# A change to a kernel

A Trainium2 kernel in Tile. Each change is traced through the code before it is run; then its result is given, and at the end why.

## The inputs

From the reference program:

~~~python
kernel_name = 'mk_xattn_seq_d2_seqx_r4_93c8c7'
~~~

The reference program's inputs, by name, type and shape:

~~~text
x: float32 [4, 512, 320]
ctx_768: float32 [4, 1601, 192]
L0_xattn_n1_g: float32 [320]
L0_xattn_n1_b: float32 [320]
L0_xattn_q1: float32 [320, 320]
L0_xattn_k1: float32 [320, 320]
L0_xattn_v1: float32 [320, 320]
L0_xattn_o1_w: float32 [320, 320]
L0_xattn_o1_b: float32 [320]
L0_xattn_n2_g: float32 [320]
L0_xattn_n2_b: float32 [320]
L0_xattn_q2: float32 [320, 320]
L0_xattn_k2: float32 [192, 320]
L0_xattn_v2: float32 [192, 320]
L0_xattn_o2_w: float32 [320, 320]
L0_xattn_o2_b: float32 [320]
L0_xattn_n3_g: float32 [320]
L0_xattn_n3_b: float32 [320]
L0_xattn_ff_w1: float32 [320, 2560]
L0_xattn_ff_b1: float32 [2560]
L0_xattn_ff_w2: float32 [1280, 320]
L0_xattn_ff_b2: float32 [320]
L1_xattn_n1_g: float32 [320]
L1_xattn_n1_b: float32 [320]
L1_xattn_q1: float32 [320, 320]
L1_xattn_k1: float32 [320, 320]
L1_xattn_v1: float32 [320, 320]
L1_xattn_o1_w: float32 [320, 320]
L1_xattn_o1_b: float32 [320]
L1_xattn_n2_g: float32 [320]
L1_xattn_n2_b: float32 [320]
L1_xattn_q2: float32 [320, 320]
L1_xattn_k2: float32 [192, 320]
L1_xattn_v2: float32 [192, 320]
L1_xattn_o2_w: float32 [320, 320]
L1_xattn_o2_b: float32 [320]
L1_xattn_n3_g: float32 [320]
L1_xattn_n3_b: float32 [320]
L1_xattn_ff_w1: float32 [320, 2560]
L1_xattn_ff_b1: float32 [2560]
L1_xattn_ff_w2: float32 [1280, 320]
L1_xattn_ff_b2: float32 [320]
~~~

## The kernel

This version passes the check below. Parts that the changes do not touch are left out, as marked.

~~~python
from collections import deque
from contextlib import ExitStack
import concourse.bass as bass
import concourse.tile as tile
from concourse import mybir
from concourse.masks import make_identity
from concourse._compat import with_exitstack
F32 = mybir.dt.float32
F32R = mybir.dt.float32r
I32 = mybir.dt.int32
AF = mybir.ActivationFunctionType
ALU = mybir.AluOpType
AX = mybir.AxisListType
PSUM = bass.MemoryType.PSUM
B, N, D = 4, 512, 320
# ... lines 16 to 20 left out
P = 128
NQ = N // P
# ... lines 23 to 50 left out
def slices(n, k):
    out, at = [], 0
    for i in range(k):
        w = n // k + (i < n % k)
        out.append((at, w))
# ... lines 56 to 59 left out
def kernel_body(ctx: ExitStack, tc: tile.TileContext, x, context, ws, out):
    nc = tc.nc
    dma = nc.sync.dma_start
    const = ctx.enter_context(tc.tile_pool(name="const", bufs=1))
    wpool = ctx.enter_context(tc.tile_pool(name="weights", bufs=1))
    one = ctx.enter_context(tc.tile_pool(name="one", bufs=1))
    two = ctx.enter_context(tc.tile_pool(name="two", bufs=2))
    three = ctx.enter_context(tc.tile_pool(name="three", bufs=3))
    shared = ctx.enter_context(tc.tile_pool(name="shared", bufs=1))
    prs = ctx.enter_context(tc.tile_pool(name="prs", bufs=9))
# ... lines 70 to 72 left out
    ident = const.tile([P, P], F32, name="ident")
    make_identity(nc, ident)
# ... lines 75 to 82 left out
    nmax = [const.tile([P, HG, 3, NQ], F32, name=f"nmax{i}") for i in range(2)]
# ... lines 84 to 88 left out
    fill = prs.tile([P, N], F32, tag="pr", name="fill")
    nc.vector.memset(fill, 1.0)
    room = {"turn": 0, "first": 0}
    def take_rooms(l):
# ... lines 93 to 103 left out
        room["in"] = [part(2 * CTX).rearrange("p (c d) -> p c d", d=CTX) for _ in range(2)]
        room["turned"] = [part(2 * CTX).rearrange("p (k w) -> p k w", k=KB) for _ in range(2)]
# ... lines 106 to 115 left out
    xs = [const.tile([P, NQ, D], F32, name=f"x{b}") for b in range(B)]
    loaded = {}
    def load_x(b):
        src = x[b].rearrange("(c p) d -> p c d", p=P)
        def part(t):
            dma(out=xs[b][:, t], in_=src[:, t])
            loaded[b] = clock["round"] if t == NQ - 1 else 1 << 30
        return [lambda t=t: part(t) for t in range(NQ)]
# ... lines 124 to 136 left out
    def now(fs):
        for f in fs:
            f()
# ... lines 140 to 151 left out
    def load_bias(l, i):
        if i > 2:
            l, i = l + 1, i - 3
        if l < L:
            load_row(brow[(3 * l + i) % 2], ws[l][("o1_b", "o2_b", "ff_b2")[i]])
# ... lines 157 to 202 left out
    def load_first(l, cols):
        n = 2 * FF // 5
        return [
# ... lines 206 to 209 left out
            for k, at, _ in FK
            for c in (i * n for i in cols)
        ]
    class Unit:
        def __init__(self, l, kind, b, g):
            self.l, self.kind, self.b, self.g = l, kind, b, g
            self.cross = kind == "cross"
            self.rows_of = None
            self.nkeys = S2 if self.cross else N
# ... lines 219 to 221 left out
            self.open = 4 if self.cross else 2
# ... lines 223 to 228 left out
            self.steps = 2 * self.nch if kind != "ff" else 2 * NHC + NQ
# ... lines 230 to 235 left out
        def kT(self):
            return kbuf[(1, 0, 2)[self.m % 3] if self.cross else 2 * (self.m % 4 == 3)]
        @property
        def q(self):
            if not self.cross and self.m % 4 == 3:
                return kbuf[2][:, N : 3 * N].rearrange("p (e n) -> p e n", e=2)
            return qbuf[3 if self.early else self.m % 3 if self.cross else self.m % 4]
        def queries(self, rows, e, t=None):
            if not self.cross:
                return self.q[rows, e, :] if t is None else self.q[rows, e, t * P : (t + 1) * P]
            q = self.q.rearrange("p d n -> p (d n)").rearrange("p (i d n) -> p d i n", i=2, d=2)
            return q[rows, e] if t is None else q[rows, e, t // 2, t % 2 * P : (t % 2 + 1) * P]
        def places(self):
            if self.cross:
# ... lines 250 to 253 left out
        def is_free(self, what):
            owned = self.cross or self.m % 4 == 3
# ... lines 256 to 260 left out
    units = []
    for l in range(L):
        for kind in ("self", "cross"):
            for b in range(B):
                for g in range(G):
                    units.append(Unit(l, kind, b, g))
        for b in range(B):
            units.append(Unit(l, "ff", b, 0))
    at = 0
    for i, u in enumerate(units):
# ... lines 271 to 273 left out
    attn = [u for u in units if u.kind != "ff"]
    for i, u in enumerate(attn):
        u.n = i
        u.before = attn[i - 1] if i else None
        u.m = (i % (2 * B * G)) % (B * G)
        u.early = u.cross and u.m == 0
        u.k0 = 0 if u.cross or u.m % 4 == 3 else u.m % 4 * N
# ... lines 281 to 284 left out
    chains = {n: deque() for n in ("divide", "project", "norm", "scale", "context", "early", "proj", "values")}
    clock = {"round": 0, "credit": 0.0, "lights": 0, "tiles": None, "ff": False}
    ALIKE = ("project", "early", "proj", "values")
    LIGHT = 0.01
    stage = [0] * B
    start = {"on": True}
# ... lines 291 to 295 left out
    def bank(name):
        i = min(range(NB), key=lambda i: bank_free[i])
        assert bank_free[i] < HELD, name
        t = psum.tile([P, 512], F32, tag=f"bank{i}", name=name)
        bank_of[id(t)] = [i, t, bank_free[i], 0.0]
        bank_free[i] = HELD
        return t
# ... lines 303 to 306 left out
    def busy(engine, us, *tiles):
        expect[engine] = max([expect[engine]] + [bank_of[id(t)][3] + 0.05 for t in tiles]) + us
        for t in tiles:
            bank_free[bank_of[id(t)][0]] = expect[engine] + 0.09
    def warm(n):
        ps = bank("wps")
        for _ in range(n):
            nc.tensor.matmul(ps[:, : 4 * P], lhsT=ident, rhs=fill, start=True, stop=True)
        written(0.86 * n, ps)
        busy("act", 0.0, ps)
    def yes():
        return True
    def add(chain, cost, f, due, ready=yes, soon=yes):
        chains[chain].append((cost if isinstance(cost, tuple) else (cost,), due, ready, soon, f))
    def late_by(n):
        if clock["tiles"] is None or sum(chains[n][0][0]) < 0.1:
            return 0
        return 0 if (n in ALIKE) == clock["tiles"] else 3
    def pick():
        heads = [
            (q[0][1] + late_by(n), n)
            for n, q in chains.items()
            if q and q[0][2]() and q[0][3]() and (q[0][0][0] != LIGHT or clock["lights"])
        ]
        return min(heads)[1] if heads else None
    def run(chain):
        costs, _, ready, _, f = chains[chain].popleft()
        assert ready(), chain
        f()
        clock["credit"] -= sum(costs)
    def pace():
        todo = []
        for q in chains.values():
            due = 1 << 30
            for costs, d, *_ in reversed(q):
                due = min(due, d)
                todo.append((due, sum(costs)))
        most = total = 0.0
        for due, cost in sorted(todo):
            total += cost
            most = max(most, total / max(1, due - clock["round"]))
        return most
    def next_cost():
        name = pick()
        return None if name is None else sum(chains[name][0][0])
    def tick():
        clock["round"] += 1
        clock["credit"] = max(-2.0, min(4.0, clock["credit"] + pace()))
    def steps(beside, lights=1):
        tick()
        clock["lights"] = lights
        clock["tiles"] = True if beside is None else None
        done = 0
        while True:
            name = pick()
            if name is None:
                break
            cost = sum(chains[name][0][0])
            if cost >= 0.1:
                share = (2.2, 1.1) if beside else (9.0, 9.0) if beside is False else (0.5, 0.75, 1.5)
                least = cost * share[done] if done < len(share) else 3.0
                if clock["credit"] < (3.0 if beside is False else least):
                    break
                done += 1
                if clock["tiles"] is not None:
                    clock["tiles"] = name in ALIKE
            run(name)
            if cost == LIGHT:
                clock["lights"] -= 1
        clock["tiles"] = None
        carry()
    def until(test, name):
# ... lines 379 to 401 stand in the diff
    readers = []
    def may_overwrite():
        return len(readers) < 2 or readers[-2]()
    def add_norm(l, b, i, put, done, due):
        xb = xs[b]
        s = {}
        alone = i == 2 and b > 0 or i == 0
        def stats(t):
            if t == 0:
                hn_used.append(b)
                s["mv"] = two.tile([P, NQ, 2], F32, tag="mv", name="mv")
            st = three.tile([P, 6], F32, tag="st6", name="st6")
            nc.vector.bn_stats(st, xb[:, t, :])
            nc.vector.bn_aggr(s["mv"][:, t, :], st)
# ... lines 416 to 425 stand in the diff
                s["turned"] = one.tile([P, DB, NQ, SLOT], F32, tag="hturned", name="hturned")
            s["hn"] = one.tile([P, D], F32, tag="hn", name="hn")
            (nc.vector if alone else nc.gpsimd).tensor_scalar(
                s["hn"], xb[:, t, :], s["mv"][:, t, 0:1], s["rstd"][:, t : t + 1], ALU.subtract, ALU.mult,
            )
            if alone:
                busy("dve", 0.4)
            s["round"] = clock["round"]
        def blocks(t):
            nc.vector.transpose(s["turned"][:, :, t, :], s["hn"])
            busy("dve", 0.45)
            s["round"] = clock["round"]
        def place():
            s["hT"] = two.tile([P, 3, N], F32, tag="hT", name="hT")
            readers.append(done)
        def move(part, band):
            k, k0, n, to = part
            dma(
                out=s["hT"][to : to + n, k, band * P : (band + 1) * P],
                in_=s["turned"][band * SLOT : (band + 1) * SLOT, k0 : k0 + n // SLOT].rearrange("p k t w -> p k (t w)"),
            )
            if band == P // SLOT - 1:
                moved[k] = clock["round"]
            left[0] -= 1
            if not left[0]:
                hn_used.remove(b)
        def spread():
            place()
            for part in parts:
                for band in range(P // SLOT):
                    bands.append((clock["round"] + 1, lambda part=part, band=band: move(part, band)))
        def affine(k, n):
            nc.gpsimd.tensor_scalar(
                s["hT"][:n, k], s["hT"][:n, k], lng[i][:n, k : k + 1], lnb[i][:n, k : k + 1], ALU.mult, ALU.add,
            )
            s["scaled"] = clock["round"]
        def biased(t):
            nc.gpsimd.tensor_tensor(xb[:, t, :], xb[:, t, :], brow[(3 * l + i) % 2], ALU.add)
        def plain(t):
            if t == 0:
# ... lines 466 to 472 stand in the diff
                )
            if start["on"]:
                busy("dve", 0.45)
            s["round"] = clock["round"]
        def turn(k, at, n):
# ... lines 478 to 485 stand in the diff
            src = ps[:n].rearrange("p (t i w) -> p t i w", t=NQ, w=SLOT)
            if start["on"] and k == 1:
                nc.vector.tensor_scalar(to, src, lng[i][:n, k : k + 1], lnb[i][:n, k : k + 1], ALU.mult, ALU.add)
            else:
# ... lines 490 to 496 stand in the diff
        ahead = 0 if first or i == 2 and b else EARLIER
        parts = [(0, 0, P, 0), (1, 4, 96, 0), (2, 7, 96, 0)]
        if i == 2:
            parts = [(0, 0, P, 0), (1, 4, P, 0), (2, 8, REST, 0), (2, 8, REST, REST)]
        sooner = 4 if first and not start["on"] else 0
        left, moved = [len(parts) * P // SLOT], {}
        def later(n, key="round"):
            return lambda: clock["round"] >= s[key] + n
        def together(f):
            return [lambda ts=ts: [f(t) for t in ts] for ts in (((0, 1), (2, 3)) if i == 2 and b else ((0,), (1,), (2,), (3,)))]
        for t, f in enumerate(together(stats)):
            add(
                "norm", LIGHT, f, due - ahead - 22 - sooner + t,
                (lambda: stage[b] == 3 * l + i and not hn_used and b in loaded) if t == 0 else yes,
                (lambda: b == 0 or clock["round"] >= loaded[b] + 5) if t == 0 else yes,
            )
        for step in range(2):
            add(
                "norm", 0.0 if step else LIGHT, lambda step=step: root(step), due - ahead - 18 - sooner + step, yes,
                (lambda: clock["round"] > s["round"]) if step else yes,
            )
        if first:
            for t in range(NQ):
                add("norm", LIGHT if start["on"] else 0.0, lambda t=t: plain(t), due - 13 - sooner + t, yes, later(1))
            for k, at, n in HK:
                add(
                    "norm", 0.58, lambda k=k, at=at, n=n: turn(k, at, n), due - 6 + 2 * k,
                    may_overwrite if k == 0 else yes, later(1 if k or start["on"] else 4),
                )
            return
        if alone:
            for t, f in enumerate(together(lambda t: (normalise(t), blocks(t)))):
                add("norm", LIGHT, f, due - ahead - 13 + t, yes, yes if t else later(1))
        else:
            for t in range(NQ):
                add("norm", 0.0, lambda t=t: normalise(t), due - ahead - 17 + 3 * t, yes, later(1))
                add("norm", LIGHT, lambda t=t: blocks(t), due - ahead - 15 + 3 * t, yes, later(2))
        add("norm", 0.0, spread, due - ahead - 6, may_overwrite, later(1))
        def there(k):
            return lambda: k in moved and (k < 2 or not left[0])
        def landed(k):
            return lambda: clock["round"] >= moved[k] + LANDS[i == 2 and b > 0] and clock["round"] > s.get("scaled", 0)
        for k, n in enumerate((P, P, P) if i == 2 else (P, 96, 96)):
            add("scale", 0.0, lambda k=k, n=n: affine(k, n), due - 6 + k, there(k), landed(k))
        add("scale", 0.0, lambda: put(s["hT"]), due - 2, yes, later(1, "scaled"))
        for t in range(NQ):
            add(
                "scale", 0.0, lambda t=t: (biased(t), s.update(scaled=clock["round"])), due - 2 + t, yes,
                later(1, "scaled"),
            )
    def until_normed(test):
        while not test():
            if chains["scale"] and chains["scale"][0][2]():
                run("scale")
            elif bands:
                bands.popleft()[1]()
            else:
                run("norm")
    CGRP = [(c0, min(2, NC2 - c0)) for c0 in range(0, NC2, 2)]
    ctx_in = {}
    def load_context(b, i):
# ... lines 558 to 575 left out
    def add_turned(b, due, gap):
        s = {}
        def turn(i):
            c0, n = CGRP[i]
            t, _ = ctx_in.pop((b, i))
            s[i] = room["turned"][i % 2]
            for c in range(n):
                nc.vector.transpose(s[i][:, :, c * 32 : (c + 1) * 32], t[:, c, :])
                busy("dve", 0.3)
# ... lines 585 to 590 left out
        for i in range(len(CGRP)):
            at = due - gap * (len(CGRP) - i)
            add("context", LIGHT, lambda i=i: turn(i), at, yes, lambda i=i: clock["round"] >= ctx_in[b, i][1] + 4)
            add("context", 0.0, lambda i=i: save(i), at + 1, yes, lambda: clock["round"] >= s["round"] + 1)
    def add_context(b, put, due, free):
        s = {}
        def load(k):
            if k == 0:
                s["cT"] = room["context"][b % 2]
            for i, (at, w) in enumerate(BANDS):
                dma(
                    out=s["cT"][:, k, at : at + w],
                    in_=saved[b][i * 32 : (i + 1) * 32, k * 3 : (k + 1) * 3, :w],
                )
            s["round"] = clock["round"]
        def later(n):
            return lambda: clock["round"] >= s["round"] + n
        for k in range(2):
            add("context", 0.0, lambda k=k: load(k), due - 14 + 2 * k, free if k == 0 else yes, later(2) if k else yes)
        add("context", 0.0, lambda: put(s), due - 2, yes, later(5))
    def lead(u):
        if u.i == 0:
            return 0
        return units[u.i - (AHEAD - 1 if u.early else 2 if u.m == 0 else 1)].start
# ... lines 615 to 620 left out
    def carry():
        room = 4
        for _, what, u in sorted(movers):
# ... lines 624 to 638 left out
    def add_proj(u):
        chain = "early" if u.early else "proj"
        due = lead(u) - (9 if u.cross else 24)
        keys_due = due - 10 if u.cross else due
        first = units[u.i - u.g]
        if u.g == 0:
            def done_with(v):
                return v.made["kv"] == G and v.vmade[1] == v.nch
            if u.cross and not u.early:
                def free():
                    return u.b < 2 or done_with(units[u.i - 2 * G])
# ... lines 650 to 653 left out
            def hold():
                until_normed(lambda: "h" in u.own)
                u.hT = u.own["h"]
                if not u.cross:
                    u.kvT = u.own["h"]
            if u.cross:
                add(chain, 0.0, hold_context, keys_due - 2, yes, lambda: "kv" in u.own)
            else:
                add(chain, 0.0, hold, due - 4, yes, lambda: "h" in u.own)
        def staged(w):
            users.append(u)
            return two.tile([P, 2 * N], F32, tag="halves", name="halves")[:, : 2 * w].rearrange("p (d n) -> p d n", d=2)
        def move(of, pairs, may, gap=0):
            def f():
                pending[of] -= 1
                u.moving[of] = clock["round"]
                for to, src in pairs():
                    queue = nc.sync
                    if start["on"]:
                        queue = (nc.sync, nc.scalar)[room["first"] % 2]
                        room["first"] += 1
                    queue.dma_start(out=to.bitcast(F32), in_=src)
                u.open -= 1
                if not u.open:
                    u.when = -9 if start["on"] else clock["round"]
            pending[of] += 1
            u.moves[of].append((f, may, gap))
            u.moving[of] = clock["round"]
            if (u.i, of, u) not in movers:
                movers.append((u.i, of, u))
        def staging_free():
            return len(users) < 2 or not users[-2].moves["q"] and (start["on"] or clock["round"] >= users[-2].moving["q"] + 4)
# ... lines 686 to 691 left out
        def both(part):
            w = N // 2
            at = part * w
            ps = bank("qkps")
            written(1.4, ps)
            busy("act", 0.4, ps)
            for k, _, n in HK:
# ... lines 699 to 728 left out
        def queries():
            w = N // 2
            ps = bank("qps")
            written(1.41, ps)
            busy("act", 0.33, ps)
            for k, _, n in HK:
# ... lines 735 to 752 left out
        def keys_of_context(part):
            at, w = KCUT[part]
            ps = bank("kps")
# ... lines 756 to 780 left out
        if not u.cross:
            for part in range(2):
                add(chain, (0.46,) * 3, lambda part=part: both(part), due - 2 + 2 * part, lambda part=part: part or staging_free())
        else:
            for part, (_, w) in enumerate(KCUT):
                add(
                    chain, 0.05 + w * 8 / 2400, lambda part=part: keys_of_context(part),
                    keys_due - 2 * (len(KCUT) - 1 - part), lambda part=part: part or keys_free(),
                )
            if u.g == 0:
                add(chain, 0.0, hold, due - (6 if u.g == 0 and not u.early else 4), yes, lambda: "h" in u.own)
            add(chain, (0.477,) * 3, queries, due - (4 if u.g == 0 and not u.early else 2), staging_free)
    def taken(to, part, ps, us):
        if False:
            nc.vector.tensor_copy(to, part)
            busy("dve", us, ps)
        else:
            nc.scalar.copy(to, part)
            busy("act", us, ps)
    def add_values(u):
        parts_k = CK if u.cross else HK
        wv = wv2 if u.cross else wv1
        def values(i, c):
            h0, h1 = PARTS[i]
            w = (h1 - h0) * DH
            ps = bank("vps")
# ... lines 807 to 809 left out
            for k, _, n in parts_k:
# ... lines 811 to 820 left out
        for i, g in enumerate((0, 2)):
            user = attn[u.n - (4, 1)[i]] if u.n else None
            w = (PARTS[i][1] - PARTS[i][0]) * DH
            def free(c, user=user):
                return u.kvT is not None and (user is None or user.valued > min(c, user.nch - 1))
            for c in range(u.nch):
                add(
                    "values", 0.05 + w / 600 * len(parts_k), lambda i=i, c=c: values(i, c),
                    units[u.i + g].start + 2 * c, lambda c=c, free=free: free(c),
                )
    def max_pairs(u):
        spans = [(at, min(512, u.nkeys - at)) for at in range(0, u.nkeys, 512)]
        if u.cross:
# ... lines 834 to 837 left out
        u.pm = two.tile([P, NQ, HG, ns], F32, tag="pm", name="pm") if ns > 1 else None
        def one_tile(j, t, s):
# ... lines 840 to 850 left out
            def reduce():
                nc.vector.tensor_reduce(to, own[0][:, :w], AX.X, ALU.max)
                busy("dve", 0.065 + w * 0.00104, *own)
            return (j,), [lambda e=e: product(e) for e in range(2)], reduce, own, lambda: own.append(bank("sps"))
        def rest_tiles(heads):
            at, n = spans[-1]
            w = n + n % 2
            pss = []
            def product(t):
                for e in range(2):
                    for j, ps in zip(heads, pss):
                        nc.tensor.matmul(
                            ps[:, t * w : (t + 1) * w],
                            lhsT=u.queries(slice(j * SLOT, (j + 1) * SLOT), e, t),
                            rhs=u.kT[j * SLOT : (j + 1) * SLOT, at : at + w],
                            start=(e == 0),
                            stop=(e == 1),
                        )
            def reduce():
                for j, ps in zip(heads, pss):
                    nc.vector.tensor_reduce(
                        u.pm[:, :, j, ns - 1], ps[:, : NQ * w].rearrange("p (t w) -> p t w", w=w)[:, :, :n], AX.X, ALU.max,
                    )
                    busy("dve", 0.6, ps)
            return heads, [lambda t=t: (product(t), product(t + 1)) for t in range(0, NQ, 2)], reduce, pss, lambda: pss.extend(bank("sps") for _ in heads)
        def entry(*tiles):
            return [lambda x=x: one_tile(*x) for x in tiles]
        if not u.cross:
            return [
                deque((False, entry((a, t, 0), (b, t, 0))) for t in range(NQ))
                for a, b in ((2, 3), (0, 1))
            ]
        out = []
        for first, (a, b) in enumerate(((2, 3), (0, 1))):
            wide = {j: deque((j, t, s) for s in range(2) for t in range(NQ)) for j in (a, b)}
            slim = {j: deque((j, t, 2) for t in range(NQ)) for j in (a, b)}
            q = deque()
            turn = 0
            for i in range(13):
                if i == 12:
                    q.append((False, [lambda a=a, b=b: rest_tiles((a, b))]))
                elif i % 2 == first or i > 7:
                    j, k = ((a, b), (b, a))[turn % 2]
                    turn += 1
                    q.append((True, entry(slim[j].popleft(), wide[k].popleft())))
                else:
                    q.append((False, entry(wide[a].popleft(), wide[b].popleft())))
            assert not any(wide.values()) and not any(slim.values())
            out.append(q)
        return out
    def max_reduce(u):
        if u.pm is not None:
            nc.vector.tensor_reduce(
                u.nm[:, :, 0, :].rearrange("p j t -> p t j"), u.pm, AX.X, ALU.max,
            )
            busy("dve", 0.25)
    def max_end(u):
        top, high, low = (u.nm[:, :, i, :] for i in range(3))
        nc.vector.tensor_reduce(
            high.bitcast(F32R), top.rearrange("p j (t o) -> p j t o", o=1), AX.X, ALU.max, negate=True
        )
        nc.vector.tensor_reduce(
            low, u.nm[:, :, 0:2, :].rearrange("p j e t -> p j t e"), AX.X, ALU.add, negate=True
        )
        turned = two.tile([P, SLOT], F32, tag="turned", name="turned")
        nc.vector.transpose(turned.rearrange("p (j c) -> p j c", j=HG), u.nm[:, :, 1:3, :].rearrange("p j e t -> p j (e t)"))
        busy("dve", 0.6)
        slots = u.rows.bitcast(F32).rearrange("(g s) n -> s g n", s=DH)[0].rearrange("g (t r) -> g t r", t=NQ)
# ... lines 919 to 925 stand in the diff
            errands.appendleft((clock["round"] + 1, yes, rows))
        else:
            rows()
    def add_finish(u):
        when = [clock["round"]]
        def since(i, n):
            return lambda: len(when) > i and clock["round"] >= when[i] + n
        def turn():
            way = o_way[u.b % 2]
            dma(out=way[:, u.g * HG : (u.g + 1) * HG].rearrange("s j n -> j s n"), in_=u.o)
            if u.g == G - 1:
                held["written"] += 1
                errands.append((clock["round"] + 3, yes, sums))
        def sums():
            den = two.tile([P, N], F32, tag="rT", name="den")[:, : H * N // P]
            dma(out=den, in_=o_way[u.b % 2][DH].rearrange("h n -> (h n)").rearrange("(p c) -> p c", p=P))
            when.append(clock["round"])
            def invert():
                nc.vector.reciprocal(den, den)
                busy("dve", 0.75)
                when.append(clock["round"])
            def save():
                dma(out=r_way[u.b % 2].rearrange("h n -> (h n)").rearrange("(p c) -> p c", p=P), in_=den)
                errands.append((clock["round"] + 3, lambda: held["open"] < 1, read))
            add("divide", LIGHT, invert, r - 20, yes, since(1, 3))
            add("divide", 0.0, save, r - 20, yes, since(2, 1))
        def read():
            held["read"] += 1
            held["open"] += 1
            aT = one.tile([P, 3, N], F32, tag="aT", name="aT")
            way, part = o_way[u.b % 2], {}
            def load(k, at, n):
                heads = slice(at // DH, (at + n) // DH)
                part[k] = two.tile([P, N], F32, tag="rT", name="rT")
                dma(out=aT[:n, k, :], in_=way[:DH, heads])
                dma(
                    out=part[k][:n],
                    in_=r_way[u.b % 2][heads].rearrange("(o j) n -> o j n", o=1).to_broadcast([DH, n // DH, N]),
                )
                when.append(clock["round"])
            def divide(k, n):
                nc.gpsimd.tensor_tensor(aT[:n, k, :], aT[:n, k, :], part[k][:n], ALU.mult)
            for k, at, n in DK[:2]:
                load(k, at, n)
# ... lines 970 to 976 stand in the diff
            cols = slice(part * D // 2, (part + 1) * D // 2)
            ps = bank("ops")
            written(0.93, ps)
            busy("dve", 0.3, ps)
            for k, at, n in DK:
                for f, m in tiles_of(P):
                    nc.tensor.matmul(
                        ps[f : f + m, : D // 2],
                        lhsT=aT[:n, k, f * NQ + t * SLOT : f * NQ + t * SLOT + m],
                        rhs=wo[:n, k, cols],
                        start=(k == 0),
                        stop=(k == 2),
                    )
            nc.vector.tensor_tensor(xs[u.b][:, t, cols], ps[:, : D // 2], xs[u.b][:, t, cols], ALU.add)
        def end(aT):
            now = clock["round"]
            for t in range(NQ):
                for part in range(2):
                    add(
                        "project", (0.317,) * 3, lambda t=t, part=part: project(aT, t, part),
                        now + 2 + u.nch * t + u.nch // 2 * part, yes, lambda: clock["round"] >= now + 1,
                    )
            add("project", 0.0, done, now + 2 + u.nch * NQ)
        def done():
            held["open"] -= 1
            after(u)
        r = when[0]
        add("divide", 0.0, turn, r - 20, lambda: u.g or held["written"] < held["read"] + 2, since(0, 2))
    late = []
    def flush():
        for f in late:
            f()
        late.clear()
    def round_of(products):
        free = [0] * HG
        slots = {}
        for rows, passes, then, tiles, take in [f() for f in products]:
            at = max(free[j] for j in rows)
            for i, p in enumerate(passes):
                slots.setdefault(at + i, []).append((p, None if i else take, then if i == len(passes) - 1 else None, tiles))
            for j in rows:
                free[j] = at + len(passes)
        expect["pe"] += 0.11
        for at in sorted(slots):
            for _, take, _, tiles in slots[at]:
                if take:
                    take()
                    expect["pe"] = max([expect["pe"]] + [bank_of[id(t)][2] + 0.05 for t in tiles])
            expect["pe"] += 0.228
            for p, _, then, tiles in slots[at]:
                p()
                if then:
                    for t in tiles:
                        bank_of[id(t)][3] = expect["pe"] + 0.17
            for _, _, then, _ in slots[at]:
                if then:
                    then()
        expect["pe"] += 0.1
    def main(u, give, nxt):
        pr, raised = {}, {}
        for todo in [e for e in errands if e[2] is u.rows_of]:
            errands.remove(todo)
            todo[2]()
        def score(c, j):
# ... lines 1041 to 1051 left out
            def exponential():
# ... lines 1053 to 1055 left out
                busy("act", 0.515, *own)
                raised[c] = expect["act"]
            return (j,), [lambda e=e: product(e) for e in range(3)], exponential, own, lambda: own.append(bank("st"))
        last = nxt is None or nxt.kind == "ff"
        def values(c):
            r = min(P, u.nkeys - c * P)
            if u.g in (0, 2):
                until(lambda: units[u.i - u.g].vmade[u.g // 2] > c, "values")
            ps = bank("av")
# ... lines 1065 to 1076 left out
            busy("dve" if last else "act", 0.52, ps)
# ... lines 1078 to 1088 left out
        for c in range(u.nch):
# ... lines 1090 to 1093 left out
            else:
                halves = []
                for odd in range(2):
# ... lines 1097 to 1100 left out
                    halves.append((not slim, [lambda j=j: score(c, j) for j in ((2, 3) if odd else (0, 1))] + pair))
                round_of([f for _, half in sorted(halves, key=lambda h: h[0]) for f in half])
            u.scored = c + 1
            if extra and u.cross:
                round_of(extra[0])
            flush()
            late.append(lambda c=c: values(c))
            if extra and not u.cross:
                round_of(extra[0])
            if last and c == u.nch - 1:
                for _ in range(4):
                    begin(units[u.i + 1])
            steps(None, 1 if extra or c == u.nch - 1 else 2)
            for i, e in enumerate(extra[1:]):
                if i and next_cost() is not None:
                    run(pick())
# ... lines 1117 to 1123 left out
    norms = deque(u for u in units if u.g == 0)
    def add_norms(i):
        while norms and norms[0].i <= i + ((1 if norms[0].b else 3) if norms[0].kind == "ff" else AHEAD + 1 if norms[0].early else 8):
# ... lines 1127 to 1129 left out
            else:
                def done(u=u):
                    return u.made["q"] == G and (u.cross or u.made["k"] == G and u.vmade[1] == u.nch)
                due = lead(u) - ((10 if u.early else 12) if u.cross else 28)
                add_norm(u.l, u.b, int(u.cross), lambda t, u=u: u.own.update(h=t), done, due)
    def natural(tokens):
        return tokens.rearrange("p (i t w) -> p t i w", t=NQ, w=SLOT)
# ... lines 1137 to 1146 left out
    def begin(u):
# ... lines 1148 to 1150 left out
        if k == 0:
            until_normed(lambda: u.hT is not None)
            begun.append(bank("fps"))
        else:
            begun.append(begun[-1])
        first_layer(u, ORDER[0], i, k, begun[-1], k == 0, False)
        written(0.86, begun[-1])
    def ff_main(u, give, nxt):
        done = 0
        def beside(room, n):
# ... lines 1161 to 1165 left out
            if done == u.steps - 1 and nxt is not None and nxt.kind != "ff":
# ... lines 1167 to 1169 left out
            for _ in range(n - 1):
# ... lines 1171 to 1194 left out
        def gate(c, pss):
# ... lines 1196 to 1198 left out
            busy("act", 0.6, pss[1])
            busy("dve", 0.66, pss[0])
        def banks():
            return [[bank("fps") for _ in range(2)] for _ in range(2)]
        pss = None
        for j, c in enumerate(ORDER):
            ahead = pss is not None
            some = []
            if not ahead:
# ... lines 1208 to 1210 left out
                pss = [some, [bank("fps") for _ in range(2)]] if some else banks()
# ... lines 1212 to 1224 left out
        ff_read.append(u)
        for t in range(NQ):
            ps = bank("yps")
# ... lines 1228 to 1237 left out
            busy("dve", 0.45, ps)
# ... lines 1239 to 1244 left out
    def before(u):
        if u.kind == "cross" and u.g == 1 and u.b + 1 < B or u.kind == "self" and u.m == EARLY - 3:
            b = u.b + 1 if u.cross else 0
            if u.l == 0:
                load_context(b, 0)
                load_context(b, 1)
                if u.cross:
# ... lines 1252 to 1254 left out
        if u.kind == "cross" and u.m == B * G - 1:
            take_weights()
            loads.extend(load_first(u.l, (0, 1, 3)) + load_ff(u.l)[2])
        if u.kind == "cross" and u.m == B * G - 3:
            take_rests()
            small, rests, _ = load_ff(u.l)
            loads.extend(small + rests)
        if u.kind == "cross" and u.m == B * G - 2:
            loads.extend(load_first(u.l, (4, 2)))
        if u.kind == "self" and u.m == EARLY - 1 and u.l == 0:
            add_turned(0, units[u.i + 1].start + 22, 2)
        if u.kind == "self" and u.m == EARLY:
            add_context(0, lambda s: units[u.i - u.m + B * G].own.update(kv=s["cT"]), u.start + 36, yes)
    def after(u):
        stage[u.b] += 1
        if u.b == B - 1:
            load_bias(u.l, ("self", "cross", "ff").index(u.kind) + 2)
            if u.kind == "self":
                loads.extend(load_out(u.l, "o2_w"))
            if u.kind == "cross" and u.l + 1 < L:
# ... lines 1275 to 1282 left out
    def at_hand(v):
        return v.when is not None and clock["round"] >= v.when + 4
    def at_once(v):
        chain = "early" if v.early else "proj"
        while not v.keyed:
            if not chains[chain][0][2]():
                for w in attn:
                    for todo in w.moves.values():
                        while todo and todo[0][1]():
                            todo.popleft()[0]()
            run(chain)
        for todo in v.moves.values():
            while todo:
                assert todo[0][1]()
                todo.popleft()[0]()
    def giver(u):
        ahead, coming = [], []
        for v in units[u.i + 1 : u.i + AHEAD + 1]:
            if v.kind == "ff":
                break
            coming.append(v)
            if v.i <= u.i + 2 or v.early:
                ahead.append(v)
                if v.pairs is None:
                    v.pairs = max_pairs(v)
        owed = 0.0
        last = clock["round"]
        def give(h, alone=False):
            nonlocal owed, last
            rounds = []
            went = clock["round"] - last if alone else 1
            last = clock["round"]
            total = 0
            most = 0.0
            urgent = None
            for v in coming:
                if v not in ahead:
                    total += v.steps
                    continue
                total += left(v)
                rest = v.start - (7 if alone else 4) - clock["round"]
                if rest > 0:
                    most = max(most, (total - rest * (not alone)) / (2 * rest))
                if left(v) and (rest == 1 or alone and rest < 1):
                    urgent = urgent or v
                    owed = max(owed, 1.0 if alone and rest > -4 else (left(v) + 1) // 2)
            owed += most * went if total else 0.0
            while owed >= 1.0 and any(left(v) for v in ahead) and not (alone and rounds and rest > -4):
                hand = [v for v in ahead if left(v) and all(v.pairs) and at_hand(v)]
                if not hand and ahead[0].start - 4 - clock["round"] > 1:
                    break
                v = hand[0] if hand else next(v for v in ahead if left(v))
                if u.kind == "self" and ahead[-1].early and urgent is None:
                    v = ahead[-1]
                    if v not in hand:
                        break
                at_once(v)
                rounds.append([f for q in v.pairs if q for f in q.popleft()[1]])
                owed -= 1.0
            owed = min(owed, 2.0)
            for v in ahead:
                mine = v.pairs[h % 2]
                if mine and not alone and at_hand(v):
                    return mine.popleft(), rounds
            return (False, []), rounds
        return give
# ... lines 1349 to 1389 stand in the diff
        add_proj(u)
    for i, u in enumerate(units):
        nxt = units[i + 1] if i + 1 < len(units) else None
        before(u)
        if u.kind == "ff":
            flush()
            now(loads)
            loads.clear()
            until_normed(lambda: u.hT is not None)
        clock["ff"] = u.kind == "ff"
        add_norms(i)
        for k in (3, SOON, AHEAD):
            v = units[i + k] if i + k < len(units) else None
            if v is not None and v.kind != "ff" and k == (SOON if not v.cross else AHEAD if v.early else 3):
                add_proj(v)
                if v.g == 0:
                    add_values(v)
        (ff_main if u.kind == "ff" else main)(u, giver(u), nxt)
_INS = ["x", "ctx_768"] + [f"L{l}_xattn_{n}" for l in range(L) for n in NAMES]
def kernel(**inputs):
    import numpy as _np
    import concourse.bacc as _bacc
    import concourse.tile as _tile
    from concourse import mybir as _mybir
    from concourse.bass_utils import run_bass_kernel_spmd as _run
    nc = _bacc.Bacc("TRN2", target_bir_lowering=False, num_devices=1)
    arrays, args = {}, {}
    for name in _INS:
        a = _np.ascontiguousarray(inputs[name])
        arrays[f"in_{name}_dram"] = a
        args[name] = nc.dram_tensor(
            f"in_{name}_dram", a.shape, _mybir.dt.from_np(a.dtype), kind="ExternalInput"
        ).ap()
    y = nc.dram_tensor("out_0_dram", (B, N, D), F32, kind="ExternalOutput").ap()
    ws = [{n: args[f"L{l}_xattn_{n}"] for n in NAMES} for l in range(L)]
    with _tile.TileContext(nc) as tc:
        kernel_body(tc, args["x"], args["ctx_768"], ws, y)
    r = _run(nc, [arrays], core_ids=[0])
    return r.results[0]["out_0_dram"]
~~~

## The check

Each version is built for the chip and then run in the instruction-level simulator with its race detector on. The run must end, and the outputs must be finite and agree with the reference within bounds. A version can fail by a data race, a semaphore race, a deadlock, NaN or inf, wrong values, a read of memory that it has not written, or a refusal by the build. The simulator fills memory that was never written with NaN and refuses most reads of bytes that still belong to an earlier tile. Tile gives a tile its slot at its first write; tiles of one tag take their slots in the order in which the code first writes them, while other ready work may be reordered; a deadlock over slots is found when the kernel is built.

## Change 1, to the kernel above

~~~diff
--- before.py
+++ after.py
@@ -379,23 +379,24 @@
         while not test():
             assert chains[name], name
             run(name)
-    def guess_root(var):
+    def guess_root(var, b):
         a, h, y, z = (two.tile([P, NQ], F32, tag=f"root{i}", name=f"root{i}") for i in range(4))
         nc.vector.tensor_scalar(a, var, EPS, None, ALU.add)
         nc.vector.tensor_scalar(
             z.bitcast(I32), a.bitcast(I32), 1, None, ALU.logical_shift_right
         )
         nc.vector.tensor_scalar(y.bitcast(I32), z.bitcast(I32), -1, 0x5F3759DF, ALU.mult, ALU.add)
-        eng = nc.vector if start["on"] else nc.gpsimd
+        eng = nc.vector if start["on"] and not b else nc.gpsimd
         eng.tensor_scalar(h, a, -0.5, None, ALU.mult)
         return h, y, z
-    def better_root(h, y, z):
-        eng = nc.vector if start["on"] else nc.gpsimd
+    def better_root(h, y, z, b):
+        eng = nc.vector if start["on"] and not b else nc.gpsimd
         eng.tensor_tensor(z, y, y, ALU.mult)
         eng.tensor_tensor(z, z, h, ALU.mult)
         eng.tensor_scalar(z, z, 1.5, None, ALU.add)
         eng.tensor_tensor(y, y, z, ALU.mult)
     hn_used = []
+    held_back = []
     EARLIER = 14
     LANDS = (4, 2)
     bands = deque()
@@ -416,10 +417,10 @@
             busy("dve", 0.65)
         def root(step):
             if step == 0:
-                s["root"] = guess_root(s["mv"][:, :, 1])
+                s["root"] = guess_root(s["mv"][:, :, 1], b)
                 s["rstd"] = s["root"][1]
             for _ in range(step + 1):
-                better_root(*s["root"])
+                better_root(*s["root"], b)
             s["round"] = clock["round"]
         def normalise(t):
             if t == 0:
@@ -466,7 +467,7 @@
                 s["hn"] = one.tile([P, DB, NQ, SLOT], F32, tag="hturned", name="hturned").rearrange("p k t w -> p (k t w)")
             for k, at, n in HK:
                 w = n // SLOT
-                (nc.vector if start["on"] else nc.gpsimd).tensor_scalar(
+                (nc.vector if start["on"] and not b else nc.gpsimd).tensor_scalar(
                     s["hn"][:, t * D + at : t * D + at + n].rearrange("p (d k) -> p k d", k=w),
                     xb[:, t, at : at + n].rearrange("p (k d) -> p k d", k=w),
                     s["mv"][:, t, 0:1], s["rstd"][:, t : t + 1], ALU.subtract, ALU.mult,
@@ -478,8 +479,13 @@
             if k == 0:
                 place()
             ps = bank("hps")
+            idle = bank("wps") if start["on"] and k == 0 else None
             for t in range(NQ):
                 nc.tensor.transpose(ps[:n, t * P : (t + 1) * P], s["hn"][:, t * D + at : t * D + at + n], ident)
+                if idle is not None and t + 1 < NQ:
+                    nc.tensor.matmul(idle[:, :P], lhsT=ident, rhs=fill[:, :P], start=True, stop=True)
+            if idle is not None:
+                busy("act", 0.0, idle)
             written(0.5, ps)
             busy("act", 0.7, ps)
             to = s["hT"][:n, k].rearrange("p (i t w) -> p t i w", t=NQ, w=SLOT)
@@ -490,7 +496,10 @@
                 nc.scalar.activation(to, src, AF.Identity, bias=lnb[i][:n, k : k + 1], scale=lng[i][:n, k : k + 1])
             if k == 2:
                 for t in range(NQ):
-                    biased(t)
+                    if start["on"] and not b:
+                        held_back.append(lambda t=t: biased(t))
+                    else:
+                        biased(t)
                 hn_used.remove(b)
                 put(s["hT"])
         first = i == 0 and (l == 0 or b > 1) or i == 1 and b == 0
@@ -919,7 +928,7 @@
         def rows():
             for i in range(P // SLOT):
                 part = slice(i * SLOT, (i + 1) * SLOT)
-                queue = (nc.sync, nc.scalar, nc.gpsimd, nc.sync)[i] if start["on"] else nc.sync
+                queue = nc.scalar if start["on"] and i % 2 else nc.sync
                 queue.dma_start(out=slots[:, :, part], in_=turned[part, :])
         if u.cross and u.before.cross:
             u.rows_of = rows
@@ -970,7 +979,7 @@
             first, second, third = DK
             add("divide", 0.0, lambda: divide(0, first[2]), r - 20, yes, since(4, 3))
             add("divide", 0.0, lambda: divide(1, second[2]), r - 20)
-            add("divide", 0.0, lambda: load(*third), r - 20, yes, since(4, 5 if u.l else 7))
+            add("divide", 0.0, lambda: load(*third), r - 20, yes, since(4, 5 if u.l and not u.cross else 7))
             add("divide", 0.0, lambda: divide(2, third[2]), r - 20, yes, since(5, 3))
             add("divide", 0.0, lambda: end(aT), r - 20)
         def project(aT, t, part):
@@ -1349,41 +1358,44 @@
     take_rooms(0)
     now(load_x(0))
     now(load_self(0))
-    load_bias(0, 0)
-    load_bias(0, 1)
-    now(load_x(1))
     add_norms(0)
     add_proj(units[0])
-    warm(5)
+    warm(7)
     until(lambda: not chains["proj"], "proj")
     at_once(units[0])
     add_proj(units[1])
     add_values(units[0])
+    load_bias(0, 0)
+    load_bias(0, 1)
+    now(load_x(1))
     run("proj")
     run("proj")
-    for _ in range(2 * NQ + 2):
-        run("norm")
+    for _ in range(4):
+        run("values")
     at_once(units[1])
+    for f in held_back:
+        f()
     add_proj(units[2])
     first = units[0]
     first.pairs = max_pairs(first)
-    for chain in ("proj", "proj", "values", None):
+    for chain in ("proj", "proj", None, None):
         round_of(first.pairs[0].popleft()[1] + first.pairs[1].popleft()[1])
         if chain:
             run(chain)
-    at_once(units[2])
-    run("values")
     max_reduce(first)
     max_end(first)
+    at_once(units[2])
+    for _ in range(6):
+        run("norm")
     loads.extend(load_x(2))
     for fs in (load_out(0, "o1_w"), load_x(3), load_cross(0)):
         loads.extend(fs)
     second = units[1]
     second.pairs = max_pairs(second)
-    for _ in range(2):
+    for _ in range(1):
         round_of(second.pairs[0].popleft()[1] + second.pairs[1].popleft()[1])
-        run("values")
-        run("values")
+    for _ in range(10-6):
+        run("norm")
     start["on"] = False
     clock["credit"] = 0.0
     for u in units[3:SOON]:
~~~

### Trace

1. The diff, hunk by hunk.
 - `guess_root`, `better_root`: a new argument `b`; the engine is `nc.vector` only when `start["on"] and not b`, else gpsimd. Tags `root0..3` (pool `two`) unchanged. New list `held_back`.
 - `root(step)`: passes `b` to both.
 - `plain`: same engine condition, on `s["hn"]`, `xb`, `s["mv"]`, `s["rstd"]`.
 - `turn`: a second bank `idle`, with three 128-column matmuls of `ident` and `fill` between the transposes.
 - `turn`, k == 2: for b = 0 at start, `biased(t)` goes into `held_back`.
 - `rows`: DMA queues become sync, scalar, sync, scalar at start.
 - `load(*third)`: wait of 7 rounds for cross units of l > 0, previously 5.
 - Prologue: `load_bias` and `load_x(1)` later, `warm(7)`, reordered `values` and `norm` runs, `at_once(units[2])` later, one advance round for `second`.

2. Callers of the changed signatures. `s["root"]` is the triple `(h, y, z)`, so `better_root(*s["root"], b)` gives four arguments to four parameters. `guess_root(s["mv"][:, :, 1], b)` gives two. `b` is the parameter of `add_norm`, so no late binding occurs. `s["rstd"] = s["root"][1]` is still `y`.

3. Legality on gpsimd for b = 1. Operands are `a, h, y, z`, `xs[1]`, `mv`, `hn`, all SBUF tiles; the Trainium skill's PSUM page forbids GpSimd only PSUM operands. The integer shift and the magic-constant step remain on `nc.vector`. The operations moved are float subtract, multiply and add. Crossing from vector to gpsimd on `z` and `y` is a tracked dependency. Each Pool operation reads the same partitions it wrote, and Tile generates the semaphores.

4. Can `idle` take the bank that `ps` holds? `bank("hps")` sets `bank_free[i] = HELD`; `bank("wps")` then takes the minimum of the others and asserts it is below HELD. `busy` for `ps` comes only afterwards, so the banks differ. For `idle`, `busy("act", 0.0, idle)` reads `bank_of[id(t)][3]`, initialised to 0.0, and sets a finite free time, so the bank is not left HELD. Each idle matmul has `start=True, stop=True` into its own bank, which cannot clear bits of the transpose bank. Nobody reads `idle`, exactly the shape of `warm`, and its last accessor is a PE instruction, so the slot is released there.

5. Is `fill` still alive? It sits in `prs`, tag "pr", bufs 9, and is written by `nc.vector.memset(fill, 1.0)` over [128, 512]. `fill[:, :P]` is read only when `start["on"] and k == 0`. For b = 0 that is during `until(... "proj")`, through `until_normed`. For b = 1 the norm chain is stats 4, root 2, plain 4, then turns; the prologue runs 6 + 4 = 10 norm entries and stops before turn 0. So the last read of `fill` precedes every exponential in `main`, where the other "pr" tiles would arise. No slot cycle results.

6. The held bias. `biased(t)` reads `brow[(3*l+i) % 2]`, which is `brow[0]` for l = 0, i = 0. Who writes it first? `load_bias(0, 0)` now stands after `at_once(units[0])`. If `biased` still ran inside `turn`, that would be a read of unwritten memory. The new branch appends four lambdas instead, and `for f in held_back: f()` stands after `load_bias(0, 0)`. The condition `start["on"] and not b` holds for b = 0 for all of its turns, because `units[0]` cannot be projected without them. Four lambdas, t = 0..3 bound by default, are run once; the list is not replayed.

7. Does anyone need `xs[0]` biased, or unbiased, in between? Its readers before that are `stats` and `plain` of b = 0, both traced before. The next touch is `project`, an add into `xs[u.b]`, which comes after the loop over units starts. The value is x + bias + projection as before. `brow[0]` is next overwritten by `load_bias(.., 2)` from `after`, later in program order.

8. `load_x(1)` later: the readiness of b = 1 stats is `stage[b] == 3*l+i and not hn_used and b in loaded`. At the first explicit `run("norm")`, stage[1] = 0, `hn_used` lost b = 0 at turn k == 2, and `loaded[1]` was set by the fourth part. During `until_normed` for b = 0 the chain stops once `"h" in u.own`, at its last turn, so b = 1 is not popped early. `assert ready()` holds.

9. The `values` chain. `add_values(units[0])` queues i = 0, c = 0..3, then i = 1, c = 0..3. `free(c)` needs `u.kvT is not None`, set by `hold`, and `user is None` since n = 0. The four runs are exactly i = 0. The old code ran 1 + 1 + 4 = 6. What of the two missing? `main` for g 0 or 2 has `until(lambda: units[u.i - u.g].vmade[u.g // 2] > c, "values")`; g = 0 needs vmade[0] = 4, present, and g = 2 makes up what is absent.

10. The proj order. Unit 1: two `run("proj")`, first ready with `len(users) < 2`. Unit 2: in the first trip of the new tuple, `users[-2]` is unit 0, whose q moves `at_once(units[0])` emptied. Its "halves" tile reuses unit 0's slot, whose reader DMAs were already traced. `at_once(units[2])` follows `max_end(first)`, still with `start["on"]`, so `when = -9`. The `may` predicates of the moves are in left-out lines; no printed owner state changes in between, since `main` has not begun.

11. The four rounds on `first`: each pops one entry of both queues, 4 + 4, so `max_reduce` and `max_end` see all tiles of `nm`. For `second`, one round pops 2 of 8, leaving 6 rather than 4. In `main(units[0])` the giver meets `at_hand` at once and offers two slots per parity before `v.start - 4`, against three wanted per parity, with `owed` adding more. The closing lines of `main` are left out, but `left(v)` and `urgent` count what remains rather than a constant.

12. PE bank pressure in that stretch: each product bank is reduced and given to `busy` within its round, so none stays HELD and every read is traced right after its matmuls.

13. `rows`: scalar may start DMAs, and the four transfers write disjoint columns `slots[:, :, part]`. Source `turned` is written by the vector transpose before. Nothing transposes by DMA there.

14. `load(*third)` later by two rounds for l > 0 cross. Tag "rT" has two slots, parts 0 and 1; both divides are queued before the third load, so its slot frees. If the next `den` is first written in the gap, it takes part 0's slot and the third takes part 1's, each released by an already queued divide. Could projecting two rounds late make `until_normed` assert on `stage`? Layer 0 cross units already use 7 with the printed dues, so that spacing is exercised; margins in layer 1 rest partly on unseen lines.

15. Weighing. The riskiest new access is the gpsimd read of `brow[0]` by the postponed bias, closed by `load_bias(0, 0)` standing before `for f in held_back`. Next is `idle` against `fill` and the banks, closed by HELD and by the chain count of ten. What remains open is a scheduling assertion in left-out lines. The forecast is a pass.

Verdict before the run: it passes the check (chance of passing: 83 in 100).

### Result

The version passed the check. It also gave the right result on a Trainium2 chip.

## Why change 1 passed

A near version read memory that it had not written, or went out of bounds:

~~~text
RuntimeError: Attempt to read data for sbuf tensor brow0_118 (id: 30) accessed memory that's uninitialized
~~~

From that version to this one:

~~~diff
--- before.py
+++ after.py
@@ -397,4 +397,5 @@
         eng.tensor_tensor(y, y, z, ALU.mult)
     hn_used = []
+    held_back = []
     EARLIER = 14
     LANDS = (4, 2)
@@ -496,5 +497,8 @@
             if k == 2:
                 for t in range(NQ):
-                    biased(t)
+                    if start["on"] and not b:
+                        held_back.append(lambda t=t: biased(t))
+                    else:
+                        biased(t)
                 hn_used.remove(b)
                 put(s["hT"])
@@ -1370,4 +1374,6 @@
         run("values")
     at_once(units[1])
+    for f in held_back:
+        f()
     add_proj(units[2])
     first = units[0]
~~~

The riskiest spot is the first bias add on `xs[0]`. The change moves `load_bias(0, 0)` from before `add_norms(0)` to after `at_once(units[0])`. The layer norm of b = 0 is run to its last `turn` earlier, inside `until(lambda: not chains["proj"], "proj")`, because `hold` calls `until_normed`. At k == 2 the old code calls `biased(t)`, which reads `brow[(3 * l + i) % 2]`, that is `brow[0]`. No DMA has filled it by then in program order, and Tile orders a read only after writes already traced.

The near version is that case. Its message names `brow0_118` as uninitialized, and the lines that differ are the list, the branch under k == 2 and the replay loop. The message does not name the reading instruction; `biased` is the likely one, since these lines alone move it.

Here the branch `if start["on"] and not b` appends four closures, and `for f in held_back: f()` stands after `load_bias(0, 0)`. The sum is unchanged: `stats` and `plain` of b = 0 read `xs[0]` before it, and `project` adds to it later. For b = 1 the ten `run("norm")` calls end before its turns, and by then `brow[0]` is loaded. The earlier passing kernel was protected by loading the biases before `add_norms(0)`. The deciding rule, that a read must follow its write in the traced program, comes from the code and the message.

The trace in hindsight. The forecast was right. Step 6 decided it: it asked who writes `brow[0]` first, named the unwritten read that would occur if `biased` stayed inside `turn`, and closed it with the place of the replay loop, as the near run confirms. Step 7 closed the value of `xs[0]`. The counts hold: 4 + 2 + 4 = 10 norm entries, 6 + 4 = 10 runs, values 6 before and 4 now. Steps 10, 11 and 14 rested partly on left-out lines: the move predicates, `left(v)` and the layer 1 margins. The pass settles those for this build, and the right result on the chip agrees.

To carry over. When a load is moved later in a prologue whose queued closures run during an earlier wait, find which closures that wait drains and check that each one reading the loaded buffer is traced after the load.
